# A change to a kernel

A Trainium2 kernel in raw Bass. Each change is traced through the code before it is run; then its result is given, and at the end why.

## The inputs

From the reference program:

~~~python
kernel_name = 'mk_perceiver_d2_seqx_r4_91a6d5'
~~~

The reference program's inputs, by name, type and shape:

~~~text
x: float32 [32, 64, 256]
ctx_1024: float32 [32, 1601, 256]
L0_xattn_W: float32 [256, 512]
L0_xattn_b: float32 [256]
L0_attn_Wq: float32 [256, 256]
L0_attn_bq: float32 [256]
L0_attn_Wk: float32 [256, 256]
L0_attn_bk: float32 [256]
L0_attn_Wv: float32 [256, 256]
L0_attn_bv: float32 [256]
L0_attn_Wo: float32 [256, 256]
L0_attn_bo: float32 [256]
L0_attn_slopes: float32 [16]
L0_ffn_w_gate: float32 [8, 256]
L0_ffn_w1: float32 [8, 256, 128]
L0_ffn_w2: float32 [8, 128, 256]
L0_ffn_w3: float32 [8, 256, 128]
L0_ffn_sw1: float32 [256, 256]
L0_ffn_sw2: float32 [256, 256]
L0_ffn_sw3: float32 [256, 256]
L0_ffn_expert_bias: float32 [8]
L1_xattn_Wq: float32 [256, 256]
L1_xattn_bq: float32 [256]
L1_xattn_Wk: float32 [256, 256]
L1_xattn_bk: float32 [256]
L1_xattn_Wv: float32 [256, 256]
L1_xattn_bv: float32 [256]
L1_xattn_Wo: float32 [256, 256]
L1_xattn_bo: float32 [256]
L1_attn_dw_w: float32 [256, 1, 4]
L1_attn_dw_b: float32 [256]
L1_attn_pw_w: float32 [256, 256]
L1_attn_pw_b: float32 [256]
L1_attn_conv_gamma: float32 [256]
L1_attn_gru_gamma: float32 [256]
L1_attn_ff_gamma: float32 [256]
L1_attn_w_hg: float32 [4, 64, 192]
L1_attn_w_out: float32 [4, 96, 64]
L1_attn_w_gate: float32 [256, 682]
L1_attn_w_value: float32 [256, 682]
L1_attn_w_ff_out: float32 [682, 256]
L1_ffn_w1: float32 [1024, 256]
L1_ffn_w2: float32 [256, 1024]
~~~

## The kernel

This version passes the check below. Parts that the changes do not touch are left out, as marked.

~~~python
from contextlib import ExitStack
import concourse.bass as bass
from concourse import mybir
F32 = mybir.dt.float32
BF16 = mybir.dt.bfloat16
F32R = mybir.dt.float32r
ACT = mybir.ActivationFunctionType
ALU = mybir.AluOpType
AX = mybir.AxisListType
P = 128
B, S, D = 32, 64, 256
KEYS = 1601
H, HD = 16, 16
C = D // P
NT = B * S // P
LN_EPS = 1e-5
KT = (KEYS + P - 1) // P
KF = KEYS // P
KR = KEYS - KF * P
KP = KT * P
NCH = (KEYS + 511) // 512
KCH = [(KEYS * n // NCH, KEYS * (n + 1) // NCH - KEYS * n // NCH) for n in range(NCH)]
NQ = len(KCH)
NTG = (KT + 3) // 4
VF = (KT + 1) // 2
STEPS = C * NQ
LEAD = 6
E, EH = 8, 128
DI = 96
FF = 682
FC = (FF + P - 1) // P
F1 = 1024
F1C = F1 // P
K = 4
W1 = HD + 1
MAGIC = 12582912.0
BIG = 3.0e38
RING = 8
# ... lines 39 to 64 stand in the diff
for _g in range(GROUPS):
    EX_M[10 + 4 * _g, "second"] = [("ex_turn", _g)]
    for _w in range(2):
        EX_M[11 + 4 * _g + 2 * _w, "first"] = [("ex_h0", 2 * _g + _w), ("ex_h1", 2 * _g + _w)]
        EX_M[11 + 4 * _g + 2 * _w, "second"] = [("ex_sum", 2 * _g + _w)]
L1_X = {(5, "B"): "conv_in", (6, "B"): "pw", (7, "B"): "gru_in", (7, "D"): "hg0", (8, "B"): "hg1", (10, "B"): "gow",
        (11, "B"): "ff_in", (11, "D"): "ff0", (12, "B"): "ff1", (12, "D"): "ff2", (13, "B"): "fow", (14, "B"): "xq",
        (15, "B"): "up0", (17, "B"): "hq", (17, "D"): "down"}
WEIGHTS = {"l0_xa": ["xa_w1", "xa_w2"], "l0_qk": ["wq", "wk"], "l0_v": ["wv"], "l0_wo": ["wo"], "l0_sw13": ["sw1", "sw3"],
           "l0_sw2": ["sw2"], "query": ["q"], "pw": ["pw"], "hg0": ["hg0"], "hg1": ["hg1"], "gow": ["gow"], "ff0": ["fg0", "fv0"],
           "ff1": ["fg1", "fv1"], "ff2": ["fg2", "fv2"], "fow": ["fo0", "fo1", "fo2"], "out": ["out0", "out1"],
           "up0": ["u0"], "up": ["u1"], "down": ["d0", "d1"], "ex_out": [f"w2_{n}" for n in range(E // 2)]}
class Chain:
    def __init__(self, eng, sem, n=0):
        self.eng, self.sem, self.n = eng, sem, n
    def __call__(self, ins):
        self.n += 1
        ins.then_inc(self.sem, 1)
    def wait(self):
        self.eng.wait_ge(self.sem, self.n)
    def go(self, ins):
        self(ins)
# ... lines 87 to 104 left out
def second_layer(b, k):
    for t in (b // 2 - 2, b // 2 - 1):
        q = STEPS * (b - 2 * t - 2) + k
        if 0 <= t < NT and q < L1_END:
            yield t, q
def first_layer(b, k):
    for i in range(NT):
        q = STEPS * b + k - L0_START[i]
        if 0 <= q < L0_END:
            yield i, q
def routing(b, k):
    for g in range(GROUPS):
        n = STEPS * b + k - ROUTE_AT[g]
# ... lines 118 to 121 left out
def query_place(b):
# ... lines 123 to 125 left out
    return (t, QUERIES_AT) if b >= 0 and b % 2 == 0 and t < NT else (None, 0)
def pieces(b, k, half):
    for what in (FIRST, SECOND)[half == "second"][k]:
        batch = b if what in OWN else b + 1
        if 0 <= batch < B and b >= -1:
            yield batch, *what
    if half == "first":
        for t, q in second_layer(b, k):
            if q == 15:
                yield t, "up", 1, 0
    for i, q in first_layer(b, k):
        for kind in L0_M.get((q, half), ()):
            yield i, kind, 0, 0
    for kind, n in EX_M.get((experts(b, k), half), ()):
        yield n, kind, 0, 0
def x_fills(b, k, place):
    t, at = query_place(b)
    if t is not None:
        if (k, place) == ((at + 1, "B") if t else (0, "D")):
            yield "query_in", t
        if (k, place) == ((at + 2, "D") if t else (1, "D")):
            yield "query", t
    for t, q in second_layer(b, k):
        if (q, place) in L1_X:
            yield L1_X[q, place], t
    if place == "A":
        if k == 3 and 0 <= b < B:
            yield "max1", b
# ... lines 154 to 162 stand in the diff
def weight_passes(b, k):
    for kind, at in (("wsum", WABS_AT), ("wround", WROUND_AT)):
        n = STEPS * b + k - at
        if 0 <= n < 8:
            yield kind, n
SLOTS = [(n // STEPS, n % STEPS) for n in range(FIRST_CYCLE, STEPS * B + L1_END)]
NUMBER, XNUMBER, USE, USES = {}, {}, {}, []
def count_all():
    def use(what, kind, cycle):
        names = [f"w13_{2 * what[0] + n}" for n in range(2)] if kind == "ex_table" else WEIGHTS.get(kind, ())
        for n, name in enumerate(names):
            USE[what, n] = len(USES)
            USES.append((what, cycle, name))
    def count(what, number, kind, cycle):
        number[what] = len(number)
        use(what, kind, cycle)
    for b, k in SLOTS:
        cycle = STEPS * b + k
        for what in x_fills(b, k, "A"):
            count(what, XNUMBER, what[0], cycle)
        for what in pieces(b, k, "first"):
# ... lines 184 to 187 left out
        for what in pieces(b, k, "second"):
# ... lines 189 to 191 left out
        for kind, n in weight_passes(b, k):
# ... lines 193 to 203 left out
def splits(b, k, late):
    g = STEPS * b + k - late
    for piece, at in enumerate((-1, 0, 1, 3)):
        n, rest = divmod(g - at, STEPS)
        if rest == 0 and 0 <= n + 1 < B:
            yield n + 1, piece
def sums(b, k):
    for j in range(1, 2 * NT):
        for c in range(C):
            if STEPS * b + k == (SUM_AT[j] - 2 + 2 * c if j > 1 else SUM_AT[j]):
                yield j, c
def max_step(b, k):
    s = STEPS * b + k + LEAD
    return s if 0 <= s < STEPS * B else None
def full(t):
    return t[tuple(slice(None) for _ in t.shape)]
def program(nc, d, out):
    with ExitStack() as ctx:
        sp = Space(nc, ctx)
        x = sp.sb("x", [P, NT, D])
# ... lines 224 to 248 left out
        stats, mv, rstd = sp.sb("stats", [P, 6]), sp.sb("mv", [P, 2]), sp.sb("rstd", [P, 1])
        first, y, rb = sp.sb("first", [P, D]), sp.sb("y", [P, D]), sp.sb("rb", [P, D])
# ... lines 251 to 269 left out
        stats0, mv0, rstd0 = sp.sb("stats0", [P, 6]), sp.sb("mv0", [P, 2]), sp.sb("rstd0", [P, 1])
# ... lines 271 to 280 left out
        logits = sp.sb("logits", [P, NT, E])
        ebias, below, upto = sp.sb("ebias", [P, E]), sp.sb("below", [P, E, E]), sp.sb("upto", [P, E, E])
        pair = sp.sb("pair", [P, NT, 2])
# ... lines 284 to 289 left out
        chosen = [sp.sb(f"chosen{s}", [P, NT, E]) for s in range(2)]
        weight = [sp.sb(f"weight{s}", [P, NT]) for s in range(2)]
# ... lines 292 to 321 left out
        (prep, var_ready, rstd_ready, sq_ready, rs_ready, rb_ready, biased, cv_ready, tanh_ready, a_ready, z_ready, h_ready,
         tf_ready, ff_ready, joined, gs_ready, xq_ready, hq_ready, x_done, stored) = (sp.sem(n) for n in (
             "prep", "var_ready", "rstd_ready", "sq_ready", "rs_ready", "rb_ready", "biased", "cv_ready", "tanh_ready", "a_ready",
# ... lines 325 to 330 left out
        (prep0, var0, rstd0_ready, norm0, biased0, half0, strips0, shifted0, exp0, p0_ready, O0_ready, th0_ready, first_kept, l0_done) = (
            sp.sem(n) for n in ("prep0", "var0", "rstd0_ready", "norm0", "biased0", "half0", "strips0", "shifted0", "exp0", "p0_ready",
# ... lines 333 to 349 left out
        def x_is_used(eng, *what):
            eng.wait_ge(x_used, XNUMBER[what] + 1)
# ... lines 352 to 355 left out
        with nc.Block() as block:
            @block.sync
            def _(sync):
                def whole(t, src, sem):
                    sync.dma_start(full(t), src).then_inc(sem, 16)
                def stream(u):
# ... lines 362 to 371 left out
                    if name in STREAM:
                        sync.dma_start(flat, d["ws"][:, STREAM.index(name), :]).then_inc(ring_landed[u % RING], 16)
                    else:
                        n = ("u0", "u1", "d0", "d1").index(name)
# ... lines 376 to 380 left out
                def load_sum(j, c):
                    sync.dma_start(summed[:, :], d["ctx"][2 * L0_TILE[j // 2] + j % 2, c]).then_inc(sum_landed, 16)
# ... lines 383 to 385 left out
                t0 = L0_TILE[0]
# ... lines 387 to 412 left out
                sync.dma_start(x[:, t0 + 1:NT, :], xs[:, t0 + 1:NT, :]).then_inc(x_in, 16)
                for b, k in SLOTS:
                    g = STEPS * b + k
                    for j in range(2, 2 * NT):
                        for c in range(C):
                            if g == SUM_AT[j] - 4 + 3 * c:
# ... lines 419 to 426 left out
                    if k == 5 and b >= -1 and b + 2 < B:
# ... lines 428 to 444 left out
                    for t, q in second_layer(b, k):
                        if q == L1_END - 1 and g + 1 < STEPS * B:
                            store(t)
                    while issued < len(USES) and USES[issued][1] <= g + 2 and USES[issued - RING][1] <= g:
                        stream(issued)
                        issued += 1
                for t in range(NT):
                    if STEPS * (2 * t + 2) + L1_END >= STEPS * B:
                        store(t)
                sync.wait_ge(stored, 16 * NT)
            @block.gpsimd
            def _(pool):
                pool.memset(raw[:, :, KEYS:KP], 0.0)
                pool.memset(neg_half[:, :], -0.5)
                pool.memset(ones[:, :], 1.0).then_inc(zeroed, 1)
                own = Chain(pool, pool_self)
                def inverse_deviation(mv_, rstd_, ready):
                    own.go(pool.tensor_scalar(rstd_[:, :], mv_[:, 1:2], LN_EPS, None, ALU.add))
                    pool.tensor_tensor(rstd_[:, :], rstd_[:, :], neg_half[:, :], ALU.pow).then_inc(ready, 1)
                def low_part(n, piece):
                    lo, hi, _ = PIECES[piece]
                    at = slice(lo * P, hi * P)
                    pool.wait_ge(high_ready, len(PIECES) * n + piece + 1)
                    for c in range(C):
# ... lines 469 to 489 stand in the diff
                    if not 0 <= b < B:
                        return
                    x_is_used(pool, "query", b // 2)
                    if b >= 2:
                        pool.wait_ge(bd_free, b - 1)
                    q = qT[:, :, (b % 2) * S:(b % 2 + 1) * S]
                    pool.tensor_tensor(bdq[b % 2][:, :, :, :], q.unsqueeze(2).to_broadcast([P, C, 2, S]),
                                       mask[:, 0:2].unsqueeze(1).unsqueeze(3).to_broadcast([P, C, 2, S]), ALU.mult).then_inc(bd_ready, 1)
                def split_max(b, c):
                    if not 0 <= b < B:
                        return
                    pool.wait_ge(nmx_ready, C * b + c + 1)
                    if b:
                        x_is_filled(pool, f"max{c}", b - 1)
                    own.go(pool.tensor_copy(mparts[c][:, :, 0], nmx[c][:, :]))
                    own.go(pool.tensor_tensor(mrest[:, :], nmx[c][:, :], mparts[c][:, :, 0], ALU.subtract))
                    own.go(pool.tensor_copy(mparts[c][:, :, 1], mrest[:, :]))
                    pool.tensor_tensor(mparts[c][:, :, 2], mrest[:, :], mparts[c][:, :, 1], ALU.subtract).then_inc(parts_ready, 1)
                    pool.wait_ge(parts_ready, C * b + c + 1)
                def queries(t, n):
                    if n == 0:
                        pool.wait_ge(q_var, t + 1)
                        inverse_deviation(qmv, qrstd, q_rstd)
# ... lines 513 to 519 left out
                def layer1(t, q):
                    if q in (3, 13):
                        pool.wait_ge(var_ready, 2 * t + (2 if q == 13 else 1))
                        inverse_deviation(mv, rstd, rstd_ready)
                    if q in (4, 6, 10):
                        inverse_norm(t, (4, 6, 10).index(q))
                    if q == 5:
                        pool.wait_ge(rb_ready, 3 * t + 1)
                        pool.tensor_tensor(first[:, :], first[:, :], pwb[:, :], ALU.add).then_inc(biased, 1)
# ... lines 529 to 547 left out
                    pool.wait_ge(cleared, 1)
                for b, k in SLOTS:
                    g = STEPS * b + k
                    if k == 0 and b >= 0:
                        block_queries(b + 1)
                    if k == 2 and b >= -1:
                        split_max(b, 1)
                        if b < 0:
                            block_queries(0)
                    if k == 6 and b >= -1:
                        split_max(b + 1, 0)
                    for n, piece in splits(b, k, 1):
                        low_part(n, piece)
                    t, at = query_place(b)
                    if t is not None:
                        if t == 0 and k == 0:
                            pool.wait_ge(in_, 112)
                        queries(t, k - at)
                    for t, q in second_layer(b, k):
                        if (t, q) == (0, 3):
                            pool.wait_ge(consts_in, 64)
                        layer1(t, q)
# ... lines 570 to 576 stand in the diff
                        clear()
                    for t, q in second_layer(b, k):
                        if q in (8, 9):
                            gates(t, q - 8)
            @block.tensor
            def _(pe):
                pe.wait_ge(basic_in, 32)
                pe.wait_ge(zeroed, 1)
                def fill(what):
                    n, kind, a, c = what
                    f, bank = NUMBER[what], bank_of(what)
                    if f >= 2:
                        pe.wait_ge(m_used[f % 2], f // 2)
                    if kind == "key":
                        k0, kn = KCH[a]
                        pe.wait_ge(low_ready, C * (len(PIECES) * n + piece_of((k0 + kn - 1) // P) + 1))
                        for at, (wp, xp) in enumerate(PARTS):
                            for cc in range(C):
                                mm = pe.matmul(bank[:, 0:kn + kn % 2], wks[wp][:, cc, c * P:(c + 1) * P], rowsT[xp][:, cc, k0:k0 + kn + kn % 2],
                                               start=(at == cc == 0), stop=(at == len(PARTS) - 1 and cc == C - 1))
                    elif kind == "value":
                        pe.wait_ge(low_ready, C * (len(PIECES) * n + piece_of(min(2 * a + 1, KT - 1)) + 1))
# ... lines 599 to 603 left out
                    elif kind == "up":
                        x_is_used(pe, "xq", n)
# ... lines 606 to 626 left out
                def layer0(what, i, kind, f, bank):
# ... lines 628 to 633 left out
                    if kind == "l0_xa":
                        wait_drained(pe, (i, "l0_turn1", 0, 0))
# ... lines 636 to 643 left out
                    if kind == "l0_qk":
                        wait_drained(pe, (i, "l0_turn2", 0, 0))
                        columns(pair_of[:, 0, :, :], weights(pe, what, 0), n0T)
                        return columns(pair_of[:, 1, :, :], weights(pe, what, 1), n0T)
                    if kind == "l0_v":
                        return tokens(bank[:, 0:D], weights(pe, what), n0T)
                    if kind == "l0_s0":
                        wait_drained(pe, (i, "l0_qk", 0, 0))
# ... lines 652 to 666 left out
                    if kind == "l0_s1":
                        return None
                    if kind in ("l0_pt0", "l0_pt1"):
# ... lines 670 to 674 left out
                    if kind in ("l0_pv0", "l0_pv1"):
                        e = int(kind[-1])
                        r = slice(e * S, (e + 1) * S)
                        wait_drained(pe, (i, "l0_v", 0, 0))
                        wait_drained(pe, (i, "l0_pt0", 0, 0))
                        wait_drained(pe, (i, "l0_pt1", 0, 0))
# ... lines 681 to 685 left out
                    if kind == "l0_wo":
                        wait_drained(pe, (i, "l0_pv1", 0, 0))
# ... lines 688 to 691 left out
                    if kind == "l0_sw13":
                        wait_drained(pe, (i, "l0_turn3", 0, 0))
                        columns(pair_of[:, 0, :, :], weights(pe, what, 0), n0T)
                        return columns(pair_of[:, 1, :, :], weights(pe, what, 1), n0T)
                    assert kind == "l0_sw2"
# ... lines 697 to 700 left out
                    wait_drained(pe, (i, "l0_sw13", 0, 0))
                    return tokens(bank[:, 0:D], weights(pe, what), hT0)
                def experts_fill(what, n, kind, f, bank):
# ... lines 704 to 715 left out
                    if kind == "ex_total":
                        pe.wait_ge(cnt_ready, GROUPS)
# ... lines 718 to 768 left out
                def scores(b, k):
                    c, g = k // NTG, k % NTG
                    step = STEPS * b + k
                    pe.wait_ge(max_used, min(STEPS * b + k + LEAD, STEPS * B))
                    if step:
                        pe.wait_ge(exp_ready, 4 * step)
                    if g == 0:
                        x_is_used(pe, f"max{c}", b)
                    ts = list(tiles(g))
# ... lines 778 to 794 left out
                def weigh(b, k):
                    if not 0 <= b < B:
# ... lines 797 to 799 left out
                    ts = list(tiles(g))
# ... lines 801 to 820 left out
                def fill_x(what):
# ... lines 822 to 844 left out
                    elif kind in ("conv_in", "gru_in", "ff_in"):
                        pe.wait_ge(rb_ready, 3 * n + ("conv_in", "gru_in", "ff_in").index(kind) + 1)
# ... lines 847 to 884 left out
                for b, k in SLOTS:
# ... lines 886 to 889 left out
                    if 0 <= b < B:
# ... lines 891 to 893 left out
                    for what in pieces(b, k, "first"):
                        fill(what)
                    for what in x_fills(b, k, "B"):
# ... lines 897 to 904 left out
                    for what in pieces(b, k, "second"):
# ... lines 906 to 909 left out
            def _(act):
                act.wait_ge(basic_in, 32)
                def drain(what):
                    n, kind, a, c = what
                    f, bank = NUMBER[what], bank_of(what)
                    if kind in ("value", "l0_xa", "l0_v", "l0_s0", "l0_s1", "l0_wo", "l0_sw2", "ex_total", "ex_sum", "ex_out"):
# ... lines 916 to 918 left out
                    if kind == "up":
                        act.wait_ge(gs_ready, n + 1)
                        act.activation(hb[:, 512:1024], bank[:, :], ACT.Gelu, scale=gs[:, 0:1]).then_inc(m_used[f % 2], 1)
# ... lines 922 to 926 left out
                    elif kind == "l0_qk":
# ... lines 928 to 936 left out
                    elif kind in ("l0_pt0", "l0_pt1"):
                        act.activation(PT[:, int(kind[-1]), :, :].rearrange("p j q -> p (j q)"), bank[:, :], ACT.Copy).then_inc(m_used[f % 2], 1)
                    elif kind in ("l0_pv0", "l0_pv1"):
                        if kind == "l0_pv1":
                            wait_drained(act, (n, "l0_pv0", 0, 0))
                        act.activation(O0[:, :, :], bank[:, 0:C * P].rearrange("p (c h q) -> p c h q", c=C, h=2)[:, :, 0, :],
                                       ACT.Copy, scale=mask[:, 0:1]).then_inc(O0_ready, 1)
                    elif kind == "l0_sw13":
                        act.activation(th0, pair_of[:, 0, :, :], ACT.Tanh, scale=0.5).then_inc(th0_ready, 1)
                    elif kind == "ex_first":
                        act.activation(firstT[:, :, :], bank[:, 0:C * E].rearrange("p (c e) -> p c e", c=C), ACT.Copy).then_inc(m_used[f % 2], 1)
                    elif kind == "ex_table":
                        if n >= 2:
                            act.wait_ge(table_in[n % 2], 64 * (n // 2))
                        act.activation(tabs[n % 2], bank[0:E, :].rearrange("p (g f) -> p g f", g=2), ACT.Copy).then_inc(m_used[f % 2], 1)
                        wait_drained(act, what)
                        act.sem_inc(tabs_ready, 1)
                    elif kind == "ex_turn":
                        for sem in table_in:
                            act.wait_ge(sem, 128)
                        act.activation(oneT.rearrange("p t g -> p (t g)"), bank[:, :], ACT.Copy).then_inc(m_used[f % 2], 1)
                    else:
                        assert kind in ("ex_h0", "ex_h1")
                        if kind == "ex_h1":
                            wait_drained(act, (n, "ex_h0", 0, 0))
# ... lines 962 to 967 stand in the diff
                    w = held(ts[0])
                    act.wait_ge(score_filled, step + 1)
                    if step >= 2:
                        act.wait_ge(weighed, step - 1)
                    for j in range(4):
                        act.activation(probT[step % 2][0:w, j, 0:len(ts), :].rearrange("p t q -> p (t q)"), SC[0:w, j, 0:len(ts) * P], ACT.Exp)\
                           .then_inc(exp_ready, 1)
                def drain_x(what):
                    kind, n = what
                    if kind not in ("query_in", "query", "conv_in", "gru_in", "ff_in", "hg0", "hg1", "ff0", "ff1", "ff2", "xq", "up0", "hq"):
                        return
                    x_is_filled(act, *what)
                    if kind == "query_in":
                        act.activation(nqT[:, :, :], Xc, ACT.Copy).then_inc(x_used, 1)
                    elif kind == "query":
                        act.wait_ge(q_scaled, 1)
                        if n:
                            act.wait_ge(bd_ready, 2 * n)
                        for c in range(C):
                            ins = act.activation(qT[:, c, :], Xc[:, c, :], ACT.Identity, bias=bq4[:, c:c + 1], scale=HD ** -0.5)
                        ins.then_inc(x_used, 1)
# ... lines 989 to 1008 left out
                    elif kind == "up0":
                        act.activation(hb[:, 0:512], X[:, :], ACT.Gelu, scale=gs[:, 0:1]).then_inc(x_used, 1)
# ... lines 1011 to 1016 left out
                    if n:
                        wait_filled(act, (n - 1, *what))
                    else:
                        act.wait_ge(zeroed, 1)
                    act.activation(rowsT[0][:, :, at], raw[:, :, at], ACT.Copy).then_inc(high_ready, 1)
                def context_sum(j, c):
                    if j == 1:
                        act.wait_ge(batch_landed, 32)
                        src = kT[c][:, 0:KEYS]
                    else:
                        act.wait_ge(sum_landed, 16 * (2 * (j - 2) + c + 1))
                        src = summed[:, :]
                    act.activation(src, src, ACT.Copy, accum_out=msum[:, j % 2, c:c + 1]).then_inc(sum_added, 1)
                    if c == C - 1:
                        act.wait_ge(sum_added, 2 * j)
                        if j >= 2:
                            wait_filled(act, (j // 2 - 1, "l0_xa", 0, 0))
                        else:
                            act.wait_ge(fast_sum, 1)
                        for e in range(j % 2 if j > 1 else 0, j % 2 + 1):
                            act.activation(means[:, :, e, :], msum[:, e, :].unsqueeze(2).to_broadcast([P, C, S]), ACT.Copy, scale=1.0 / KEYS)\
                               .then_inc(mean_ready, 1)
# ... lines 1039 to 1050 stand in the diff
                        if n == 0:
                            act.wait_ge(score_shifted, g + 1)
# ... lines 1053 to 1058 stand in the diff
                        drain(what)
                    for what in x_fills(b, k, "D"):
                        drain_x(what)
                    for n, piece in splits(b, k, 0):
                        high_part(n, piece)
            @block.vector
            def _(dve):
                own = Chain(dve, dve_self)
                go = own.go
                def spread(t, n):
                    return t.unsqueeze(len(t.shape)).to_broadcast(list(t.shape) + [n])
                def normalized(out_, rows_, mv_, rstd_):
                    return dve.tensor_scalar(out_, rows_, mv_[:, 0:1], rstd_[:, 0:1], ALU.subtract, ALU.mult)
                def statistics(rows_, stats_, mv_, ready):
                    go(dve.bn_stats(stats_[:, :], rows_))
                    dve.bn_aggr(mv_[:, :], stats_[:, :]).then_inc(ready, 1)
                def drain(what):
                    n, kind, a, c = what
                    f, bank = NUMBER[what], bank_of(what)
                    if kind == "value":
                        wait_filled(dve, what)
                        m = min(2 * a + 2, KT) - 2 * a
# ... lines 1081 to 1091 left out
                def drain_layer0(what, i, kind, f, bank):
                    xi = x[:, L0_TILE[i], :]
                    pair_of = bank.rearrange("p (a b t) -> p a b t", a=2, b=2)
                    if kind in ("l0_xa", "l0_wo"):
                        wait_filled(dve, what)
                        dve.wait_ge(biased0, 2 * i + (1 if kind == "l0_xa" else 2))
                        dve.tensor_tensor(xi, bank[:, 0:D], xi, ALU.add).then_inc(m_used[f % 2], 1)
                        wait_drained(dve, what)
                        statistics(xi, stats0, mv0, var0)
                    elif kind == "l0_v":
                        wait_filled(dve, what)
                        dve.tensor_tensor(V0[:, :], bank[:, 0:D], bv0[:, :], ALU.add).then_inc(m_used[f % 2], 1)
                    elif kind in ("l0_s0", "l0_s1"):
                        wait_filled(dve, what)
                        m = int(kind[-1])
                        dve.tensor_tensor(SA[:, m, :, :, :, :].rearrange("p j c b k -> p (j c) b k"),
                                          bank.rearrange("p (a b k) -> p a b k", a=4, b=2),
                                          alibi[:, m, :, :].unsqueeze(2).to_broadcast([P, 4, 2, S]), ALU.add).then_inc(m_used[f % 2], 1)
                    elif kind in ("l0_pv0", "l0_pv1"):
                        e = int(kind[-1])
                        dve.wait_ge(O0_ready, 2 * i + e + 1)
                        dve.scalar_tensor_tensor(out=oT0[:, :, e, :], in0=bank[:, 0:C * P].rearrange("p (c h q) -> p c h q", c=C, h=2)[:, :, 1, :],
                                                 scalar=mask[:, 1:2], in1=O0[:, :, :], op0=ALU.mult, op1=ALU.add).then_inc(m_used[f % 2], 1)
                    elif kind == "l0_sw13":
                        dve.wait_ge(th0_ready, i + 1)
                        go(dve.scalar_tensor_tensor(out=u0, in0=th0, scalar=1.0, in1=pair_of[:, 0, :, :], op0=ALU.add, op1=ALU.mult))
                        dve.scalar_tensor_tensor(out=hT0, in0=u0, scalar=0.5, in1=pair_of[:, 1, :, :], op0=ALU.mult, op1=ALU.mult)\
                            .then_inc(m_used[f % 2], 1)
                    elif kind == "l0_sw2":
                        wait_filled(dve, what)
                        dve.tensor_copy(logits[:, i, :], bank[:, D:D + E])
                        dve.tensor_tensor(xi, bank[:, 0:D], xi, ALU.add).then_inc(m_used[f % 2], 1)
                        wait_drained(dve, what)
                        dve.sem_inc(l0_done, 1)
                def layer0(i, q):
                    xi = x[:, L0_TILE[i], :]
# ... lines 1128 to 1135 stand in the diff
                        normalized(n0[:, :], xi, mv0, rstd0).then_inc(norm0, 1)
                def softmax_start(i):
                    wait_drained(dve, (i, "l0_s0", 0, 0))
                    wait_drained(dve, (i, "l0_s1", 0, 0))
                    go(dve.tensor_reduce(rowmax[:, :], SAs, AX.X, ALU.max))
                    dve.tensor_tensor(SAs, SAs, spread(rowmax[:, :], S), ALU.subtract).then_inc(shifted0, 1)
                def softmax_end(i):
                    dve.wait_ge(exp0, i + 1)
                    go(dve.tensor_reduce(rowsum[:, :], SAs, AX.X, ALU.add))
                    go(dve.reciprocal(rowsum[:, :], rowsum[:, :]))
                    dve.tensor_tensor(SAs, SAs, spread(rowsum[:, :], S), ALU.mult).then_inc(p0_ready, 1)
                def route(g, n):
                    at = slice(4 * g, 4 * g + 4)
                    pairs = bsc[:, :, :].rearrange("p t (g a) -> p t g a", a=2)
                    def others(sc, m):
                        return sc.unsqueeze(2).to_broadcast([P, 4, m, m])
                    def ties(m):
                        return below[:, 0:m, 0:m].unsqueeze(1).to_broadcast([P, 4, m, m])
                    if n == 0:
                        dve.wait_ge(l0_done, 4 * g + 4)
                        go(dve.tensor_reduce(m1[:, :], logits[:, at, :], AX.X, ALU.max))
# ... lines 1157 to 1200 left out
                def experts_step(e):
# ... lines 1202 to 1206 left out
                    if e >= 9 and (e - 9) % 4 == 0 and e < 9 + 4 * GROUPS:
# ... lines 1208 to 1256 left out
                        dve.tensor_reduce(nmx[c][:, :], mx[c][:, :, :], AX.X, ALU.max, negate=True).then_inc(nmx_ready, 1)
                def drain_x(what):
                    kind, n = what
                    if kind in ("max0", "max1"):
                        x_is_filled(dve, kind, n)
                        dve.tensor_copy(mT[n % 2][int(kind[-1])][:, :], X.bitcast(BF16)[:, 0:P]).then_inc(x_used, 1)
                    elif kind == "sums":
                        x_is_filled(dve, kind, n)
                        oTb = oT[:, :, n % 2 * S:(n % 2 + 1) * S]
                        dve.reciprocal(oTb, Xg).then_inc(x_used, 1)
                        x_is_used(dve, kind, n)
                        dve.tensor_tensor(oTb, osb[:, :, :], oTb, ALU.mult).then_inc(oT_ready, 1)
                    elif kind == "wabs":
                        x_is_filled(dve, kind, n)
                        dve.tensor_scalar(wsc[:, :], X[:, 0:2], 1.0 / (F1 * D), 1e-5, ALU.mult, ALU.max).then_inc(x_used, 1)
                        x_is_used(dve, kind, n)
                        own(dve.tensor_scalar(wfac[:, :], wsc[:, :], 1.0 / 127.0, None, ALU.mult))
                        own(dve.tensor_scalar(whalf[:, 0:2], wsc[:, :], 0.5, None, ALU.mult))
                        go(dve.tensor_scalar(whalf[:, 2:4], wsc[:, :], -0.5, None, ALU.mult))
                    elif kind == "out":
                        x_is_filled(dve, kind, n)
# ... lines 1278 to 1283 stand in the diff
                            dve.wait_ge(biased, n + 1)
                        ins = dve.tensor_tensor(y[:, :], X[:, 0:D], (first if kind == "pw" else y)[:, :], ALU.add)
                        ins.then_inc(x_used, 1)
                        x_is_used(dve, kind, n)
                        squares(y)
                    elif kind in ("ff0", "ff1", "ff2"):
                        r = int(kind[-1])
                        dve.wait_ge(tf_ready, 3 * n + r + 1)
                        go(dve.scalar_tensor_tensor(out=fu[:, :, :], in0=tf[:, :, :], scalar=1.0, in1=Xf[:, 0, :, :], op0=ALU.add, op1=ALU.mult))
                        dve.scalar_tensor_tensor(out=ff[:, 2 * r:2 * r + 2, :], in0=fu[:, :, :], scalar=0.5, in1=Xf[:, 1, :, :],
                                                 op0=ALU.mult, op1=ALU.mult).then_inc(ff_ready, 1)
                        dve.wait_ge(ff_ready, 3 * n + r + 1)
                        dve.sem_inc(x_used, 1)
                    elif kind == "fow":
                        x_is_filled(dve, kind, n)
                        dve.wait_ge(joined, n + 1)
                        xi = x[:, TILE[n], :]
                        dve.tensor_tensor(xi, X[:, 0:D], y[:, :], ALU.add).then_inc(x_used, 1)
                        x_is_used(dve, kind, n)
                        statistics(xi, stats, mv, var_ready)
                    elif kind == "down":
                        x_is_filled(dve, kind, n)
                        xi = x[:, TILE[n], :]
                        dve.scalar_tensor_tensor(out=xi, in0=X[:, 0:D], scalar=es[:, 0:1], in1=xi, op0=ALU.mult, op1=ALU.add).then_inc(x_used, 1)
                        x_is_used(dve, kind, n)
                        dve.sem_inc(x_done, 1)
                def squares(rows_):
                    dve.tensor_tensor_reduce(rb[:, :], rows_[:, :], rows_[:, :], 1.0, 0.0, ALU.mult, ALU.add, ss[:, 0:1]).then_inc(sq_ready, 1)
                def scaled(t, n, rows_):
                    dve.wait_ge(rs_ready, 3 * t + n + 1)
                    dve.tensor_scalar(rb[:, :], rows_[:, :], rs[:, 0:1], float(D) ** 0.5, ALU.mult, ALU.mult).then_inc(rb_ready, 1)
                def queries(t, n):
                    xi = x[:, TILE[t], :]
                    if n == 0:
                        dve.wait_ge(l0_done, L0_PLACE.index(t) + 1)
                        if TILE[t] == 0:
                            dve.wait_ge(experts_done, 1)
                        statistics(xi, qstats, qmv, q_var)
                    if n == (1 if t else 0):
                        dve.wait_ge(q_rstd, t + 1)
# ... lines 1324 to 1344 stand in the diff
                        for c in range(C):
                            own(dve.tensor_scalar(cvv[:, c, :, :], uT[:, c, :, 0:S], dw[:, c, 0:1], dwb[:, c:c + 1], ALU.mult, ALU.add))
                        for n in range(1, K):
                            own.wait()
                            for c in range(C):
                                ins = dve.scalar_tensor_tensor(out=cvv[:, c, :, :], in0=uT[:, c, :, n:n + S], scalar=dw[:, c, n:n + 1],
                                                               in1=cvv[:, c, :, :], op0=ALU.mult, op1=ALU.add)
                                if n < K - 1:
                                    own(ins)
                        ins.then_inc(cv_ready, 1)
                    if q in (8, 9):
                        r = q - 8
                        h = slice(2 * r, 2 * r + 2)
                        dve.wait_ge(tanh_ready, 2 * t + r + 1)
                        dve.tensor_scalar(a[:, h, :], tg[:, h, :], -0.5, 0.5, ALU.mult, ALU.add).then_inc(a_ready, 1)
                        own(dve.tensor_scalar(th[:, h, :], th[:, h, :], 0.0, 0.5, ALU.min, ALU.mult))
                        dve.wait_ge(a_ready, 2 * t + r + 1)
                        own(dve.memset(a[:, h, :].rearrange("p h (b l) -> p (h b) l", l=S)[:, :, 0:1], 0.0))
                        x_is_used(dve, f"hg{r}", t)
                        own.wait()
                        go(dve.tensor_tensor(v[:, h, :], v[:, h, :], th[:, h, :], ALU.add))
# ... lines 1366 to 1369 left out
                    if q == 13:
                        dve.wait_ge(rstd_ready, 2 * t + 2)
                        go(normalized(y[:, :], xi, mv, rstd))
# ... lines 1373 to 1383 left out
                def hidden_scale(t):
                    wait_drained(dve, (t, "up", 1, 0))
                    x_is_used(dve, "up0", t)
# ... lines 1387 to 1430 left out
                for b, k in SLOTS:
# ... lines 1432 to 1442 left out
                        if (i, q) == (0, 6):
                            split_weights()
                    for t, q in second_layer(b, k):
                        layer1(t, q)
                    for n, step in routing(b, k):
                        if step == 0:
                            route(n, step)
                    for what in x_fills(b, k, "A"):
                        drain_x(what)
                    for what in pieces(b, k, "first"):
                        drain(what)
                    for what in x_fills(b, k, "B"):
                        drain_x(what)
                    maxima(b, k)
                    if k == 0 and 0 <= b - 1 < B:
                        dve.wait_ge(o_ready, b)
                        dve.tensor_copy(osb[:, :, :], Og).then_inc(o_used, 1)
                    for what in x_fills(b, k, "C"):
                        drain_x(what)
                    for what in pieces(b, k, "second"):
                        drain(what)
# ... lines 1464 to 1472 stand in the diff
                            route(n, step)
                    experts_step(experts(b, k))
                    for what in x_fills(b, k, "D"):
                        drain_x(what)
                    for kind, n in weight_passes(b, k):
                        weight_pass(kind, n)
                    if (b, k) == (0, 0):
                        dve.wait_ge(consts_in, 64)
                        go(dve.tensor_scalar(gam[:, :, :], gam[:, :, :], 1.0, None, ALU.add))
                        go(dve.tensor_tensor(dw[:, :, :], dw[:, :, :], gam[:, 0, :].unsqueeze(2).to_broadcast([P, C, K]), ALU.mult))
                        dve.sem_inc(prep, 1)
                dve.wait_ge(x_used, len(XNUMBER))
def kernel(**inputs):
    import numpy as np
    import concourse.bacc as bacc
    from concourse.bass_utils import run_bass_kernel_spmd
    a = {k: np.ascontiguousarray(v) for k, v in inputs.items()}
    f = np.float32
    def lhs(w):
        return np.ascontiguousarray(w.reshape(-1, P, w.shape[1]).transpose(1, 0, 2))
    def col(v):
# ... lines 1494 to 1534 left out
    ins = {
        "x": a["x"].reshape(B * S, D),
        "ctx": np.ascontiguousarray(a["ctx_1024"].transpose(0, 2, 1)).reshape(B, C, P, KEYS),
# ... lines 1538 to 1547 left out
        "pair": (2 * (np.array(L0_TILE)[None, :, None] * P + r[:, None, None]) + np.arange(2)[None, None, :]).astype(f),
# ... lines 1549 to 1560 left out
    out = nc.dram_tensor("out_0_dram", (B * S, D), F32, kind="ExternalOutput").ap()
    program(nc, d, out)
    res = run_bass_kernel_spmd(nc, [{f"in_{k}_dram": v for k, v in ins.items()}], core_ids=[0])
    return res.results[0]["out_0_dram"].reshape(B, S, D)
~~~

## The check

Each version is built for the chip and then run in the instruction-level simulator with its race detector on. The run must end, and the outputs must be finite and agree with the reference within bounds. A version can fail by a data race, a semaphore race, a deadlock, NaN or inf, wrong values, a read of memory that it has not written, or a refusal by the build. The simulator fills memory that was never written with NaN and refuses most reads of bytes that still belong to an earlier tile.

## Change 1, to the kernel above

~~~diff
--- before.py
+++ after.py
@@ -39,26 +39,26 @@
 PARTS = ((0, 1), (1, 0), (0, 0))
 assert NTG == NQ == 4 and VF == 7
 TILE = list(range(1, NT)) + [0]
-L0_PLACE = [0, 1, 2, 3, NT - 1] + list(range(4, NT - 1))
+L0_PLACE = list(range(8)) + [NT - 1] + list(range(8, NT - 1))
 L0_TILE = [TILE[p] for p in L0_PLACE]
-L0_START = [-21, -9, 3, 15, 27] + [39 + 14 * n for n in range(NT - 5)]
-SUM_AT = [-20, -20, -15, -9] + [L0_START[i] + (-5, 0)[e] for i in range(2, NT) for e in range(2)]
+L0_START = [-25, -11] + [3 + 14 * n for n in range(NT - 2)]
+SUM_AT = [-24, -24, -18, -11] + [L0_START[i] + (-5, 1)[e] for i in range(2, NT) for e in range(2)]
 GROUPS = 4
-ROUTE_AT = [L0_START[4 * g + 3] + 12 for g in range(GROUPS)]
+L0_END = 14
+ROUTE_AT = [L0_START[4 * g + 3] + L0_END for g in range(GROUPS)]
 EXPERTS_AT = ROUTE_AT[-1]
 WABS_AT, WROUND_AT = 0, 9
-FIRST_CYCLE = -24
+FIRST_CYCLE = -28
 QUERIES_AT = 3
 L1_END = 19
 EXPERTS_END = EXPERTS_AT + 28
 STREAM = ["xa_w1", "xa_w2", "wq", "wk", "wv", "wo", "sw1", "sw3", "sw2", "q", "pw", "hg0", "hg1", "gow",
           "fg0", "fg1", "fg2", "fv0", "fv1", "fv2", "fo0", "fo1", "fo2", "out0", "out1"] + \
          [f"w13_{g}" for g in range(E)] + [f"w2_{n}" for n in range(E // 2)] + [f"b{n}" for n in range(8)]
-L0_M = {(1, "first"): ["l0_turn1"], (1, "second"): ["l0_xa"], (2, "first"): ["l0_turn2"], (2, "second"): ["l0_qk"],
-        (3, "first"): ["l0_v"], (3, "second"): ["l0_s0", "l0_s1"], (6, "second"): ["l0_pt0"], (7, "first"): ["l0_pt1"],
-        (7, "second"): ["l0_pv0"], (8, "first"): ["l0_pv1"], (8, "second"): ["l0_wo"], (10, "first"): ["l0_turn3"],
-        (10, "second"): ["l0_sw13"], (11, "first"): ["l0_sw2"]}
-L0_END = 12
+L0_M = {(1, "second"): ["l0_turn1"], (2, "first"): ["l0_xa"], (3, "second"): ["l0_turn2"], (4, "first"): ["l0_qk"],
+        (4, "second"): ["l0_v"], (5, "second"): ["l0_s0", "l0_s1"], (8, "second"): ["l0_pt0"], (9, "first"): ["l0_pt1"],
+        (9, "second"): ["l0_pv0"], (10, "first"): ["l0_pv1"], (10, "second"): ["l0_wo"], (12, "second"): ["l0_turn3"],
+        (13, "first"): ["l0_sw13"], (13, "second"): ["l0_sw2"]}
 EX_M = {(0, "second"): [("ex_first", 0)], (8, "second"): [("ex_total", 0)], (26, "second"): [("ex_out", 0)]}
 for _n in range(4):
     EX_M[1 + _n, "second"] = [("ex_table", _n)]
@@ -154,9 +154,9 @@
         if k == 7 and 0 <= b + 1 < B:
             yield "max0", b + 1
     if place == "C":
-        if k == 1 and 0 <= b - 1 < B:
+        if k == 2 and 0 <= b - 1 < B:
             yield "sums", b - 1
-        if k == 2 and 0 <= b - 1 < B and (b - 1) % 2:
+        if k == 3 and 0 <= b - 1 < B and (b - 1) % 2:
             yield "out", b - 1
         if STEPS * b + k == WABS_AT + 8:
             yield "wabs", 0
@@ -469,21 +469,16 @@
                         pool.tensor_tensor(rowsT[1][:, c, at], raw[:, c, at], rowsT[0][:, c, at], ALU.subtract).then_inc(low_ready, 1)
                 def layer0(i, q):
                     xi = x[:, L0_TILE[i], :]
-                    if q == 0:
-                        pool.wait_ge(var0, 3 * i + 1)
+                    if q in (0, 2, 11):
+                        pool.wait_ge(var0, 3 * i + (0, 2, 11).index(q) + 1)
                         inverse_deviation(mv0, rstd0, rstd0_ready)
                     if q == 1:
                         pool.wait_ge(norm0, 3 * i + 1)
                         pool.tensor_tensor(xi, xi, xab[:, :], ALU.add).then_inc(biased0, 1)
-                        pool.wait_ge(var0, 3 * i + 2)
-                        inverse_deviation(mv0, rstd0, rstd0_ready)
-                    if q == 2:
+                    if q == 3:
                         pool.wait_ge(norm0, 3 * i + 2)
                         pool.tensor_tensor(xi, xi, bo0[:, :], ALU.add).then_inc(biased0, 1)
-                    if q == 9:
-                        pool.wait_ge(var0, 3 * i + 3)
-                        inverse_deviation(mv0, rstd0, rstd0_ready)
-                    if q == 10 and L0_TILE[i] == 0:
+                    if q == 12 and L0_TILE[i] == 0:
                         pool.wait_ge(norm0, 3 * i + 3)
                         pool.tensor_copy(first8[:, :], n0[0:E, :]).then_inc(first_kept, 1)
                 def block_queries(b):
@@ -570,7 +565,7 @@
                     for i, q in first_layer(b, k):
                         if (i, q) == (0, 1):
                             pool.wait_ge(xab_in, 16)
-                        if (i, q) == (0, 2):
+                        if (i, q) == (0, 3):
                             pool.wait_ge(early_in, 128)
                         layer0(i, q)
                     if (b, k) == (-3, 0):
@@ -962,6 +957,9 @@
                         elif n:
                             wait_drained(act, (n - 1, "ex_h1", 0, 0))
                         act.activation(thE[:, :, :], bank.rearrange("p (t f) -> p t f", t=2)[:, :, 0:EH], ACT.Tanh, scale=0.5).then_inc(ex_tanh, 1)
+                def load_table(b, k, func):
+                    if any(q == 15 for t, q in second_layer(b, k)):
+                        act.preload_act_table(func)
                 def exps(b, k):
                     step = STEPS * b + k
                     ts = list(tiles(k % NTG))
@@ -1039,12 +1037,13 @@
                 for b, k in SLOTS:
                     if 0 <= b < B:
                         exps(b, k)
+                    load_table(b, k, ACT.Gelu)
                     if (b, k) == (-1, 0):
                         act.wait_ge(in_, 112)
                     for what in pieces(b, k, "first"):
                         drain(what)
                     for i, q in first_layer(b, k):
-                        if q == 5:
+                        if q == 7:
                             act.wait_ge(shifted0, i + 1)
                             act.activation(SAs, SAs, ACT.Exp).then_inc(exp0, 1)
                     for g, n in routing(b, k):
@@ -1053,6 +1052,7 @@
                             act.activation(score[:, :, :], score[:, :, :], ACT.Exp).then_inc(score_exp, 1)
                     for what in x_fills(b, k, "B"):
                         drain_x(what)
+                    load_table(b, k, ACT.Exp)
                     for j, c in sums(b, k):
                         context_sum(j, c)
                     for what in pieces(b, k, "second"):
@@ -1128,8 +1128,8 @@
                     if q == 0:
                         dve.wait_ge(x_in if i else x0_in, 32 if i else 16)
                         statistics(xi, stats0, mv0, var0)
-                    if q in (1, 2, 10):
-                        n = (1, 2, 10).index(q)
+                    if q in (1, 3, 12):
+                        n = (1, 3, 12).index(q)
                         dve.wait_ge(rstd0_ready, 3 * i + n + 1)
                         if n == 0 and i and L0_TILE[i - 1] == 0:
                             dve.wait_ge(first_kept, 1)
@@ -1278,6 +1278,8 @@
                         dve.wait_ge(q_biased, n // 2 + 1)
                         xi = x[:, TILE[n // 2], :]
                         dve.tensor_tensor(xi, X[:, 0:D], xi, ALU.add).then_inc(x_used, 1)
+                        x_is_used(dve, kind, n)
+                        statistics(xi, stats, mv, var_ready)
                     elif kind in ("pw", "gow"):
                         x_is_filled(dve, kind, n)
                         if kind == "pw":
@@ -1324,21 +1326,16 @@
                         normalized(nq[:, :], xi, qmv, qrstd).then_inc(q_norm, 1)
                 def layer1(t, q):
                     xi = x[:, TILE[t], :]
-                    if q == 3:
-                        x_is_used(dve, "out", 2 * t + 1)
-                        statistics(xi, stats, mv, var_ready)
                     if q == 4:
                         dve.wait_ge(rstd_ready, 2 * t + 1)
                         go(normalized(first[:, :], xi, mv, rstd))
                         squares(first)
-                    if q == 5:
-                        scaled(t, 0, first)
-                    if q == 7:
-                        scaled(t, 1, y)
-                    if q == 11:
-                        scaled(t, 2, y)
                 def layer1_later(t, q):
                     xi = x[:, TILE[t], :]
+                    if q == 4:
+                        scaled(t, 0, first)
+                    if q in (6, 10):
+                        scaled(t, 1 + q // 10, y)
                     if q == 5:
                         x_is_used(dve, "conv_in", t)
                         cvv = cv[:, :, :].rearrange("p c (b l) -> p c b l", l=S)
@@ -1464,9 +1461,9 @@
                     for t, q in second_layer(b, k):
                         layer1_later(t, q)
                     for i, q in first_layer(b, k):
-                        if q == 4:
+                        if q == 6:
                             softmax_start(i)
-                        if q == 5:
+                        if q == 7:
                             softmax_end(i)
                     for n, step in routing(b, k):
                         if step:
~~~

### Trace

1. Hunks in order.
 - Constants: `L0_PLACE`, `L0_START`, `SUM_AT`, `L0_END` 12→14, `ROUTE_AT`, `FIRST_CYCLE` -24→-28, and `L0_M` re-timed.
 - `x_fills`: "sums" moves to k=2 and "out" to k=3 (X bank, `x_used`).
 - Pool `layer0`: rstd0 at q 0, 2, 11; bias adds at 1, 3; `first8` at 12.
 - Pool: the `early_in` wait moves to (0,3).
 - Act: `load_table` is defined and called twice; layer-0 Exp moves to q=7.
 - DVE `layer0`: normalisations at 1, 3, 12.
 - DVE "out": gains `statistics(xi, stats, mv, var_ready)`.
 - DVE `layer1`: loses q=3 statistics; `scaled` moves to `layer1_later` at 4, 6, 10.
 - DVE softmax: start at q=6, end at q=7.

2. Layer-0 starts. NT=16, STEPS=8. Starts are -25, -11, 3, 17, ..., 185, each 14 apart, equal to `L0_END`, so tiles do not overlap. Slots begin at -28 = (-4,4). At b=-4, `pieces` and `second_layer` yield no batch or layer-1 tile.

3. Does each tile finish before its query? The query lines are partly left out. `block_queries(b + 1)` at k=0 must find the query done, which puts t≥1 at b=2t-2, k=3, that is cycle 16t-13, and t=0 near -8. The "l0_sw2" drain is at start+13.
 - t=0: -12 against -8. t=1: 2 against 3. t=2: 16 against 19.
 - t=7 (i=7, start 73): 86 against 99. t=8 (i=9, start 101): 114 against 115.
 - t=14 (i=15): 198 against 211. t=15 is i=8, long done.
 The tightest gap is one slot, and `dve.wait_ge(l0_done, ...)` is met by an earlier DVE instruction. Closed.

4. Experts. `ROUTE_AT` = 31, 87, 143, 199, each one slot after the fourth tile's q=13, so `l0_done, 4 * g + 4` is already issued. `EXPERTS_END` = 227, and the query of t=15 is at 16·15-13 = 227. "ex_out" is at 225; step 27 falls at 226. The `experts_done` increment is left out, but the wait guards it and steps 0 to 27 all precede slot 227.

5. Layer-0 semaphores for one tile.
 - DVE q=0 gives var0 3i+1; pool q=0 gives rstd0 3i+1; DVE q=1 normalises and pool q=1 adds `xab`.
 - "l0_turn1" is (1, second) and "l0_xa" (2, first). Its DVE drain waits `biased0` 2i+1 from the previous slot and gives var0 3i+2. Pool q=2 waits for it.
 - DVE q=3 normalises, pool q=3 adds `bo0`. "l0_wo" at (10, second) waits `biased0` 2i+2 and gives var0 3i+3. Pool q=11, then DVE q=12.
 The index tuples (0,2,11) and (1,3,12) give 0,1,2. Can pool overwrite `rstd0` while DVE reads it? var0 3i+2 follows the drain, which follows `biased0`, which follows `norm0`. Closed. `n0` at q=3 replaces what turn1 read: "l0_xa" waited for turn1's drain, and that path leads to this rstd0.

6. Matmul chain. qk at (4, first) follows turn2 (3, second). "l0_s0","l0_s1" stay adjacent at (5, second), which matters because the s1 fill returns `None`. `softmax_start` at q=6 late waits both drains. Act Exp at q=7 waits `shifted0`; `softmax_end` at q=7 late waits `exp0`; pt0 is (8, second). turn3 (12, second), sw13 (13, first), sw2 (13, second) follow with `wait_drained` lines between. No same-slot cycle appears.

7. Means. For i=2, j=4: loads at -6, -3; sums at -4, -2. j=5: loads at 0, 3; sums at 2, 4. "l0_xa" reads at 5, first half. j=1 sums at -24, xa at -23. j=2 loads at -22, -19, sums at -20, -18; j=3 loads at -15, -12, sums at -13, -11, and tile 1 reads at -9. Last tile: sums at 178, 180, 184, 186, xa at 187. Overwriting `means` waits for the earlier xa by `wait_filled(act, (j // 2 - 1, "l0_xa", 0, 0))`. `load_sum`'s guarding lines are left out, but each load still follows the preceding sum in slot order.

8. "out" and `var_ready`. n=2t+1 is drained at b=2t+2, k=3, exactly q=3 of tile t. Pool at q=3 waits `var_ready` 2t+1. Can DVE before place C need pool's later work of that slot? Pool's `layer0` follows `layer1`, but DVE needs rstd0 and `biased0` from earlier slots, and `low_part` precedes `layer1`. So no cycle. `x_is_used(dve, kind, n)` separates the write of `xi` from its statistics, and the increments per tile remain two ("out", then "fow"). `mv`'s last reader was tile t-1 at q=13, whereas t-1 is now at q=19. Closed.

9. `scaled` now waits `rs_ready` in the same slot. Pool's `inverse_norm` at 4, 6, 10 needs `sq_ready`: q=4 from DVE `layer1`, q=6 and 10 from "pw" and "gow" drained at place B, all ahead of `layer1_later`. Does pool reach it? Before it come `split_max` (k=2, 6; maxima of k=1, 5), `low_part` (k=2, 4) and `queries`. The DVE query call is not in the printed late part of the loop, so it stands earlier. Indices `1 + q // 10` give 1 and 2; PE's conv_in, gru_in and ff_in at 5, 7, 11 wait `rb_ready` 3n+1, 2, 3. Pool's write of `first` at q=5 waits `rb_ready` 3t+1. Closed.

10. "sums" at k=2 follows the `osb` copy at k=0, and "out" one slot later waits on `oT_ready`. The next rewrite of `osb` is at the next k=0. The sums' PE operand lines are left out; nothing printed overwrites `osb` or `oT` between.

11. `first8`: tile 0 is i=8; pool copies at 87+12=99, and DVE's next q=1 at 102 waits `first_kept`. Sound.

12. `act.preload_act_table(func)` runs only where q=15: Gelu before "up" and "up0", Exp after. Could the layer-0 Exp at q=7 between them run under the Gelu set? The Trainium skill (ScalarE: Activation LUTs) states that a missing function gives wrong values, but that a back-end pass puts a load before every activation needing one. So an extra load costs only time. Whether the builder accepts the call cannot be seen.

13. Pool `clear()` stays at (-3,0), now beside q=1 of tile 0; its body is left out, and nothing printed makes it wait on layer 0. `split_weights()` at (0,6) moves to -19, well before keys at -7; its waits are left out.

14. No fault follows from the printed lines. The riskiest new access is the statistics of `xi` in "out", closed by `x_is_used(dve, kind, n)` and pool's `var_ready` wait. Remaining doubt lies in `preload_act_table` and the slot-keyed hidden lines. The forecast is a pass.

Verdict before the run: it passes the check (chance of passing: 77 in 100).

### Result

The version passed the check. It also gave the right result on a Trainium2 chip.

## Why change 1 passed

A near version deadlocked:

~~~text
DeadlockException: Deadlock detected!
simulate(): machine quiescent with 20 timeline(s) still parked — deadlock:
  core 0 I-2011: parked on SemWait { wait: SyncWait { sync_type: semaphore, id: 142, ant_name: Some("q_var"), wait_mode: sem_ge_imm, wait_value: Some(6), wait_reg: None }, receive_overhead_ns: 35 }
  core 0 I-28074: parked on SemWait { wait: SyncWait { sync_type: semaphore, id: 100, ant_name: Some("m_filled0"), wait_mode: sem_ge_imm, wait_value: Some(120), wait_reg: None }, receive_overhead_ns: 8 }
[cut]
~~~

From that version to this one:

~~~diff
--- before.py
+++ after.py
@@ -40,5 +40,5 @@
 assert NTG == NQ == 4 and VF == 7
 TILE = list(range(1, NT)) + [0]
-L0_PLACE = [0, 1, 2, 3, 4, NT - 1] + list(range(5, NT - 1))
+L0_PLACE = list(range(8)) + [NT - 1] + list(range(8, NT - 1))
 L0_TILE = [TILE[p] for p in L0_PLACE]
 L0_START = [-25, -11] + [3 + 14 * n for n in range(NT - 2)]
~~~

The place most easily broken is the slot distance between a tile's last layer-0 step and its query. DVE issues both in order: `dve.sem_inc(l0_done, 1)` in the "l0_sw2" drain at start+13, and `dve.wait_ge(l0_done, L0_PLACE.index(t) + 1)` at about 16t-13 for t≥1. If the wait comes first in DVE's stream, DVE blocks on its own later increment. This rule comes from the code.

The near version had `[0, 1, 2, 3, 4, NT - 1] + list(range(5, NT - 1))`, which put t=5 at i=6: start 59, done at 72, query at 67. DVE would wait there for `l0_done` 7, so it would never raise `q_var`. The message shows an instruction parked on `q_var` with value 6, which is pool's `pool.wait_ge(q_var, t + 1)` for t=5. The `m_filled0` wait is likely a consequence.

`list(range(8)) + [NT - 1] + list(range(8, NT - 1))` inserts tile 0 three places later. Then t=5 starts at 45 and is done at 58, against 67. The first delayed tile, t=8 at i=9, starts at 101 and is done at 114, against 115. The gap is also one slot for t=1: 2 against 3.

The trace in hindsight. The forecast was right. Step 3 decided it: it set each tile's layer-0 end against its query and found the one-slot gaps at t=1 and t=8, which is the relation the near version broke at t=5. Step 3's query slots are inferred, because part of `query_place` is left out; the near version's `q_var` value 6 fits them. Step 9's placing of the DVE query call, step 10's operands of the "sums" and "out" fills and step 13's bodies of `clear()` and `split_weights()` rest on left-out lines. The pass settles that the builder accepts `preload_act_table`, and that none of these left-out lines fails in this version.

To carry over. When a software-pipelined schedule's starts or tile order change, compute for every tile the slot of the increment and the slot of the wait, above all where one in-order engine issues both and an inserted tile delays those after it.
